# A change to a kernel

A Trainium2 kernel in Tile. Each change is traced through the code before it is run; then its result is given, and at the end why.

## The inputs

From the reference program:

~~~python
kernel_name = 'mk_xattn_ffn_d2_seqx_r4_e822e7'
~~~

The reference program's inputs, by name, type and shape:

~~~text
x: float32 [16, 512, 256]
ctx_1024: float32 [16, 64, 256]
mask_SxS2_bk0: bool [512, 64]
mask_BxS2_bk1: bool [16, 64]
L0_xattn_Wq: float32 [256, 256]
L0_xattn_bq: float32 [256]
L0_xattn_Wk: float32 [256, 256]
L0_xattn_bk: float32 [256]
L0_xattn_Wv: float32 [256, 256]
L0_xattn_bv: float32 [256]
L0_xattn_Wo: float32 [256, 256]
L0_xattn_bo: float32 [256]
L0_ffn_Wr: float32 [256, 8]
L0_ffn_br: float32 [8]
L0_ffn_W_up: float32 [4, 256, 682]
L0_ffn_b_up: float32 [4, 682]
L0_ffn_W_down: float32 [8, 682, 256]
L0_ffn_b_down: float32 [8, 256]
L1_xattn_wq: float32 [256, 256]
L1_xattn_bq: float32 [256]
L1_xattn_wk: float32 [256, 256]
L1_xattn_bk: float32 [256]
L1_xattn_wv: float32 [256, 256]
L1_xattn_bv: float32 [256]
L1_xattn_wo: float32 [256, 256]
L1_xattn_bo: float32 [256]
L1_ffn_Wg: float32 [8, 256, 256]
L1_ffn_Wu: float32 [8, 256, 256]
L1_ffn_Wd: float32 [8, 256, 256]
L1_ffn_Wr: float32 [256, 8]
L1_ffn_temperature: float32 [1]
~~~

## The kernel

This version passes the check below. Parts that the changes do not touch are left out, as marked.

~~~python
import math
from contextlib import ExitStack
import numpy as np
import concourse.bass as bass
import concourse.tile as tile
from concourse import mybir
from concourse.masks import make_identity
from concourse._compat import with_exitstack
F32 = mybir.dt.float32
F32R = mybir.dt.float32r
F16 = mybir.dt.float16
BF16 = mybir.dt.bfloat16
# ... lines 13 to 17 left out
PSUM = bass.MemoryType.PSUM
DRAM = bass.MemoryType.DRAM
P = 128
B, S, D = 16, 512, 256
SK = 64
H, HD = 16, 16
NP = H // 2
VW = 2 * HD + 2
NT = B * S
NJ = S // P
NC = D // P
NE = 8
CAP = NT // NE
# ... lines 31 to 34 left out
FLAST = FCH[-1][1]
ROW = D + NE
I1 = 256
EPS = 1e-5
NEG = -100000000.0
BIG = 1e30
# ... lines 41 to 46 stand in the diff
def bc(ap, axis, shape):
    return ap.unsqueeze(axis).to_broadcast(shape)
@with_exitstack
def xattn_moe_kernel(ctx: ExitStack, tc: tile.TileContext, a: dict, out: bass.AP):
    nc = tc.nc
    const = ctx.enter_context(tc.tile_pool(name="const", bufs=1))
    dram = ctx.enter_context(tc.tile_pool(name="dram", bufs=1, space=DRAM))
    x1_d = dram.tile([NT, D], F32, name="x1_d")
    h1_d = dram.tile([NT, ROW], F32, name="h1_d")
    w1_d = dram.tile([NE, P, 3 * 2 * NC * I1], F32, name="w1_d")
    k_d = [dram.tile([2, B, D, 2 * SK], F32, name=f"k_d{n}") for n in range(2)]
    q_d = [dram.tile([B, 2, D, S], F32, name=f"q_d{n}") for n in range(2)]
    nm_d = [dram.tile([B, 32, S], F32, name=f"nm_d{n}") for n in range(2)]
    ident = const.tile([P, P], F32, name="ident")
    make_identity(nc, ident)
    esh = const.tile([P, 1], F32, name="esh")
    nc.gpsimd.memset(esh, ESH)
    neg = const.tile([P, 1], F32, name="neg")
    nc.gpsimd.memset(neg, NEG)
    ones2 = const.tile([32, 2, SK], F32, name="ones2")
    nc.gpsimd.memset(ones2, 1.0)
    nc.gpsimd.affine_select(
        out=ones2, in_=ones2, pattern=[[-2, 2], [0, SK]], compare_op=ALU.is_ge,
        fill=0.0, base=0, channel_multiplier=1,
    )
    nc.gpsimd.affine_select(
        out=ones2, in_=ones2, pattern=[[2, 2], [0, SK]], compare_op=ALU.is_ge,
# ... lines 74 to 80 left out
    nc.vector.tensor_scalar(odd[:, 0:1], odd[:, 0:1], -1.0, 1.0, ALU.mult, ALU.add)
    users = {}
    def take(t, b):
        assert users.get(id(t)) is None, "still in use"
        users[id(t)] = b
    def leave(t):
        users[id(t)] = None
    def keyed(n, pool, nk, nv):
        lay[n]["kst"], lay[n]["vbd"] = [], []
        for i in range(nk):
            k = pool.tile([P, NP, 2 * SK], F32R, name=f"kst{i}")
            nc.vector.memset(k.bitcast(F32), 0.0)
            nc.vector.tensor_copy(
                k[KR:P], bc(ones2.rearrange("r i k -> r (i k)"), 1, [32, NP, 2 * SK])
            )
            lay[n]["kst"].append(k)
        for i in range(nv):
            v = pool.tile([P, NP, 3, VW], BF16, name=f"vbd{i}")
            nc.vector.memset(v, 0.0)
            nc.vector.memset(v[0:64, :, 0, HD : HD + 1], 1.0)
            nc.vector.memset(v[64:128, :, 0, VW - 1 : VW], 1.0)
            lay[n]["vbd"].append(v)
    lay = {}
    def layer(n, pool):
        w = {}
        for k in "qo":
            for s in "hl":
                w[k + s] = pool.tile([P, NC, D], F32R, name=f"w{k}{s}{n}")
        w["v3"] = pool.tile([P, B // 2, 3, D], BF16, name=f"v3{n}")
        w["bq"] = pool.tile([P, NC], F32, name=f"bq{n}")
        w["bo"] = pool.tile([P, D], F32, name=f"bo{n}")
        lay[n] = w
    def products(ps, pairs):
        last = len(pairs) - 1
        for i, ((lh, ll), (rh, rl)) in enumerate(pairs):
# ... lines 116 to 121 stand in the diff
        ve = wk.tile([P, NJ], F32, tag="ln_ve", name="ln_ve")
        rs = wk.tile([P, NJ], F32, tag="ln_rs", name="ln_rs")
        t = wk.tile([P, NJ], F32, tag="ln_t", name="ln_t")
        for j in range(NJ):
            nc.vector.bn_stats(st[:, j, :], x[:, j, :])
        for j in range(NJ):
            nc.vector.bn_aggr(mv[:, j, :], st[:, j, :])
        v = nc.vector
        v.tensor_scalar(ve, mv[:, :, 1], EPS, None, ALU.add)
        v.tensor_scalar(
            rs.bitcast(I32), ve.bitcast(I32), -0.5, float(0x5F3759DF), ALU.mult, ALU.add
        )
        for _ in range(3):
            v.scalar_tensor_tensor(t, rs, -0.5, rs, ALU.mult, ALU.mult)
            v.tensor_tensor(t, t, ve, ALU.mult)
            v.scalar_tensor_tensor(rs, t, 1.5, rs, ALU.add, ALU.mult)
        if act:
            v.scalar_tensor_tensor(t, mv[:, :, 0], -1.0, rs, ALU.mult, ALU.mult)
# ... lines 140 to 142 left out
                )
        else:
            for j in range(NJ):
                nc.vector.tensor_scalar(
                    h[:, j, :], x[:, j, :], mv[:, j, 0:1], rs[:, j : j + 1], ALU.subtract, ALU.mult
                )
# ... lines 149 to 170 stand in the diff
                for c in range(NC)
            ])
# ... lines 173 to 209 stand in the diff
                    nc.tensor.matmul(
                        sc[:, bass.ts(k, P)], lhsT=T[:KR, p, bass.ts(j, P)], rhs=kst[:KR, p, :],
                        start=True, stop=True,
                    )
# ... lines 214 to 229 stand in the diff
                ps[:32, bass.ts(j, P)], nm[:, j].rearrange("p i s q -> p (i s q)").bitcast(F32), ident
            )
        nmT = wk.tile([32, S], F32, tag="nmT", name="nmT")
        nc.scalar.copy(nmT, ps[:32, :])
        nc.sync.dma_start(out=nm_d[n][b], in_=nmT)
# ... lines 235 to 245 stand in the diff
            if n == 1:
                nc.vector.scalar_tensor_tensor(e, ps, 0.0, penT, ALU.min, ALU.add)
                nc.scalar.activation(e, e, AF.Exp, bias=esh)
            else:
# ... lines 250 to 312 stand in the diff
                    ((oT[0][:, 2 * k + c, :], oT[1][:, 2 * k + c, :]), (w["oh"][:, c, :], w["ol"][:, c, :]))
                    for c in range(NC)
# ... lines 315 to 323 stand in the diff
        nc.sync.dma_start(out=w["bq"], in_=a[f"bq{n}"])
        nc.vector.tensor_scalar(w["bq"], w["bq"], 0.25, None, ALU.mult)
        bk = sp.tile([P, NC], F32, name=f"bk{n}")
        nc.sync.dma_start(out=bk, in_=a[f"bk{n}"])
        bv = sp.tile([P, D], F32, name=f"bv{n}")
        nc.sync.dma_start(out=bv, in_=a[f"bv{n}"].partition_broadcast(P))
        cx = sp.tile([P, NC, B * SK], F32, tag="big", name="cx")
        nc.sync.dma_start(out=cx, in_=a["ctxT"].rearrange("(c p) k -> p c k", p=P))
        cT = [sp.tile([P, NC, B * SK], F32R, tag=f"cT{s}", name=f"cT{s}") for s in "hl"]
        def load(k, hi, lo, scale=1.0):
            t = sp.tile([P, NC, D], F32, tag="wst", name="wst", bufs=2)
            nc.sync.dma_start(out=t, in_=a[f"W{k}{n}"].rearrange("(c p) m -> p c m", p=P))
            nc.scalar.activation(hi, t, AF.Copy, scale=scale)
            nc.vector.scalar_tensor_tensor(lo, t, scale, hi, ALU.mult, ALU.subtract)
        wk_ = [sp.tile([P, NC, D], F32R, tag=f"wk{s}", name=f"wk{s}") for s in "hl"]
        wv_ = [sp.tile([P, NC, D], F32R, tag=f"wv{s}", name=f"wv{s}") for s in "hl"]
        load("k", *wk_)
        for c in range(NC):
            nc.scalar.copy(cT[0][:, c, :], cx[:, c, :])
            nc.vector.tensor_tensor(cT[1][:, c, :], cx[:, c, :], cT[0][:, c, :], ALU.subtract)
        load("q", w["qh"], w["ql"], 0.25)
        yield
        for m in range(NC):
            for half in range(2):
                cols = bass.ts(half, 512)
                ps = bank("k")
                products(ps, [
                    ((wk_[0][:, c, bass.ts(m, P)], wk_[1][:, c, bass.ts(m, P)]), (cT[0][:, c, cols], cT[1][:, c, cols]))
# ... lines 352 to 354 left out
                kf = sp.tile([P, 512], F32, tag="kf", name="kf", bufs=2)
                nc.scalar.activation(kf, ps, AF.Identity, bias=b1)
                kk = [sp.tile([P, 8, 2, SK], F32R, tag=f"kk{s}", name=f"kk{s}", bufs=2) for s in "hl"]
                for i in range(2):
                    o1 = odd[:, i : i + 1]
                    kv = kf.rearrange("p (b k) -> p b k", k=SK)
                    nc.scalar.activation(kk[0][:, :, i], kv, AF.Copy, scale=o1)
                    nc.vector.scalar_tensor_tensor(kk[1][:, :, i], kv, o1, kk[0][:, :, i], ALU.mult, ALU.subtract)
                for s in range(2):
                    nc.sync.dma_start(
                        out=k_d[n][s, bass.ts(half, 8), bass.ts(m, P)].rearrange("b p k -> p b k"),
                        in_=kk[s].rearrange("p b i k -> p b (i k)").bitcast(F32),
                    )
                yield
        load("v", *wv_)
        load("o", w["oh"], w["ol"])
        yield
        for t in range(B // 2):
            ps = bank("v")
            products(ps[:, :D], [
                ((cT[0][:, c, bass.ts(t, P)], cT[1][:, c, bass.ts(t, P)]), (wv_[0][:, c, :], wv_[1][:, c, :]))
                for c in range(NC)
            ])
            v = sp.tile([P, D], F32, tag="vv", name="vv", bufs=2)
            nc.vector.tensor_tensor(v, ps[:, :D], bv, ALU.add)
            nc.vector.tensor_copy(w["v3"][:, t, 0, :], v)
            nc.gpsimd.tensor_tensor(v, v, w["v3"][:, t, 0, :], ALU.subtract)
            nc.vector.tensor_copy(w["v3"][:, t, 1, :], v)
            nc.gpsimd.tensor_tensor(w["v3"][:, t, 2, :], v, w["v3"][:, t, 1, :], ALU.subtract)
            yield
    def copy_dve(o, i):
        nc.vector.tensor_copy(o, i)
    def copy_act(o, i):
        nc.scalar.copy(o, i)
    hp = ctx.enter_context(tc.tile_pool(name="hp", bufs=1))
    gates = hp.tile([P, NJ, NE, B], F32, name="gates")
    with tc.tile_pool(name="wa1", bufs=1) as w1, tc.tile_pool(name="pa", bufs=8, space=PSUM) as pa:
        stack = ctx.enter_context(ExitStack())
        def bank(name):
            return pa.tile([P, 512], F32, tag="bank", name=name)
        layer(0, w1)
        keyed(0, w1, 3, 2)
        with tc.tile_pool(name="setup0", bufs=1) as sp:
            for _ in prepare(0, sp, bank):
                pass
        wk = stack.enter_context(tc.tile_pool(name="wa", bufs=2))
        wr0 = w1.tile([P, NC, NE], F32, name="wr0")
        nc.sync.dma_start(out=wr0, in_=a["Wr0"].rearrange("(c p) e -> p c e", p=P))
# ... lines 403 to 426 stand in the diff
                    nc.tensor.matmul(
                        ps[:, bass.ts(j, NE)], lhsT=hT[:, c, bass.ts(j, P)], rhs=wr0[:, c, :],
                        start=(c == 0), stop=(c == NC - 1),
                    )
            z = wk.tile(sh, F32, tag="z", name="z")
            nc.vector.tensor_tensor(
                z, ps[:, : NJ * NE].rearrange("p (j e) -> p j e", e=NE), bc(br0, 1, sh), ALU.add
            )
            zs = wk.tile([P, NJ], F32, tag="zs", name="zs")
# ... lines 436 to 460 stand in the diff
            tc.tile_pool(name="pb", bufs=8, space=PSUM) as pb:
        def bank(name):
            return pb.tile([P, 512], F32, tag="bank", name=name)
        stackb = ctx.enter_context(ExitStack())
        grp = w1.tile([P, 8, 16], F32, name="grp")
# ... lines 466 to 474 left out
        bup = w1.tile([P, NE // 2, NF], F32, name="bup")
        nc.sync.dma_start(out=bup, in_=a["b_up"])
        def split_w(hi, lo, t):
            nc.scalar.copy(hi, t)
            nc.gpsimd.tensor_tensor(lo, t, hi, ALU.subtract)
        def load_up(g):
            w = [wp.tile([P, NC, F0], F32R, tag=f"wup{s}", name=f"wup{s}") for s in "hl"]
            for c in range(NC):
                t = wp.tile([P, F0], F32, tag="wst", name="wst")
                nc.sync.dma_start(out=t, in_=a["W_up"][g, bass.ts(c, P), :])
                split_w(w[0][:, c, :], w[1][:, c, :], t)
            return w
        def load_down(e):
            w = [wp.tile([P, NF, D], F32R, tag=f"wdn{s}", name=f"wdn{s}") for s in "hl"]
            full = (NF - 1) * FC
            t = wp.tile([P, NF, D], F32, tag="wst2", name="wst2", bufs=1)
# ... lines 491 to 501 left out
        posf = w1.tile([P, NJ, NE, B], F32, name="posf")
        with tc.tile_pool(name="tk", bufs=1) as tk, tc.tile_pool(name="setup1", bufs=1) as sp:
# ... lines 504 to 510 left out
            ps = bank("ps_g")
            for j in range(NJ):
                nc.tensor.transpose(ps[:, bass.ts(j, P)], gates[:, j].rearrange("p e b -> p (e b)"), ident)
            nc.vector.tensor_copy(v.rearrange("r p j -> r j p"), ps.rearrange("r (j p) -> r j p", j=NJ))
            v = v.rearrange("r p j -> r (p j)")
            def over_rows(m, x, name):
                t = bank(name)
                nc.tensor.matmul(t[:, 0:1], lhsT=m, rhs=x, start=True, stop=True)
                return t[:, 0:1]
            kv = prepare(1, sp, bank)
            thr = tk.tile([P, 1], I32, name="thr")
            nc.vector.memset(thr, 0)
            with tc.tile_pool(name="tk2", bufs=2) as t2:
                for bit in range(29, -1, -1):
                    cand = t2.tile([P, 1], I32, tag="cand", name="cand")
                    nc.vector.tensor_scalar(cand, thr, 1 << bit, None, ALU.bitwise_or)
                    ge = t2.tile([P, S], F32, tag="ge", name="ge")
                    cnt = t2.tile([P, 1], F32, tag="cnt", name="cnt")
                    nc.vector.tensor_scalar(
                        ge, v, cand.bitcast(F32), None, ALU.is_ge, ALU.add, accum_out=cnt
# ... lines 531 to 535 left out
                    if bit % 2 == 0:
                        next(kv, None)
            for _ in kv:
                pass
            thf = thr.bitcast(F32)
            gt = tk.tile([P, S], F32, name="gt")
            ngt = tk.tile([P, 1], F32, name="ngt")
            nc.vector.tensor_scalar(gt, v, thf, None, ALU.is_gt, ALU.add, accum_out=ngt)
            eq = tk.tile([P, S], F32, name="eq")
            nc.vector.tensor_scalar(eq, v, thf, None, ALU.is_equal)
            zero = tk.tile([P, S], F32, name="zero")
            nc.gpsimd.memset(zero, 0.0)
            run = tk.tile([P, S], F32, name="run")
            nc.vector.tensor_tensor_scan(run, eq, zero, 0.0, ALU.add, ALU.add)
            room = tk.tile([P, 1], F32, name="room")
            nc.vector.tensor_scalar(room, over_rows(same, ngt, "ps_gt"), -1.0, float(CAP), ALU.mult, ALU.add)
            nc.vector.tensor_tensor(room, room, over_rows(low, run[:, S - 1 : S], "ps_eq"), ALU.subtract)
            sel = tk.tile([P, S], F32, name="sel")
            nc.vector.scalar_tensor_tensor(sel, run, room, eq, ALU.is_le, ALU.mult)
            nc.vector.tensor_tensor(sel, sel, gt, ALU.add)
            run2 = tk.tile([P, S], F32, name="run2")
            nc.vector.tensor_tensor_scan(run2, sel, zero, 0.0, ALU.add, ALU.add)
            off = tk.tile([P, 1], F32, name="off")
            nc.vector.tensor_copy(off, over_rows(low, run2[:, S - 1 : S], "ps_off"))
            slot = tk.tile([P, P, NJ], F32, name="slot")
            nc.vector.scalar_tensor_tensor(
                slot.rearrange("r p j -> r (p j)"), run2, off, sel, ALU.add, ALU.mult
            )
            ps = bank("ps_s")
            for j in range(NJ):
                nc.tensor.transpose(ps[:, bass.ts(j, P)], slot[:, :, j], ident)
            nc.vector.tensor_copy(posf.rearrange("p j e b -> p (j e b)"), ps)
        flat = "p j e b -> p (j e b)"
        posi = w1.tile([P, NJ, NE, B], I32, name="posi")
        lo = w1.tile([P, NJ, NE, B], F16, name="lo")
        hi = w1.tile([P, NJ, NE, B], F16, name="hi")
        part = w1.tile([P, NJ * NE * B], I32, name="part")
# ... lines 573 to 577 left out
        iota = w1.tile([P, P], F16, name="iota")
# ... lines 579 to 586 left out
        blk = w1.tile([P, B], F32, name="blk")
        nc.gpsimd.iota(blk, [[4, B]], base=0, channel_multiplier=0, allow_small_or_imprecise_dtypes=True)
# ... lines 589 to 595 left out
        wk = stackb.enter_context(tc.tile_pool(name="wb", bufs=2))
        wm = stackb.enter_context(tc.tile_pool(name="wbm", bufs=1))
        def select(e):
# ... lines 599 to 626 left out
            idx = wk.tile([P, NS], I32, tag="idx", name="idx", bufs=3)
            nc.vector.scalar_tensor_tensor(idx, pid[:, :NS], 128.0, part, ALU.mult, ALU.add)
            toks = []
            for t in range(NS):
                tok = wk.tile([P, ROW], F32, tag="tok", name="tok", bufs=12)
                nc.gpsimd.indirect_dma_start(
                    out=tok, out_offset=None, in_=h1_d[:, :],
                    in_offset=bass.IndirectOffsetOnAxis(ap=idx[:, t : t + 1], axis=0),
                )
                toks.append(tok)
            return idx, toks
        mids = []
        for i in range(2):
# ... lines 640 to 643 left out
            mids.append((mh, ml))
        def split_expert(e):
            for i, k in enumerate(("Wg", "Wu", "Wd")):
# ... lines 647 to 653 left out
                nc.vector.scalar_tensor_tensor(w[:, 1], t, s, w[:, 0], ALU.mult, ALU.subtract)
# ... lines 655 to 658 left out
                yield
        def background():
            for e in range(NE):
                yield from split_expert(e)
        bg = background()
        chosen = {0: select(0)}
        for e in range(NE):
            if e + 1 < NE:
# ... lines 667 to 671 left out
            idx, toks = chosen.pop(e)
            wup, wdn = wups[g], wdns.pop(e)
            for half in range(CAP // 512):
                tT = [wk.tile([P, NC, 512], F32R, tag=f"tT{s}", name=f"tT{s}") for s in "hl"]
                for c in range(NC):
                    ps = bank("ps_tT")
                    for i in range(4):
                        nc.tensor.transpose(ps[:, bass.ts(i, P)], toks[4 * half + i][:, bass.ts(c, P)], ident)
                    split_ps(tT[0][:, c, :], tT[1][:, c, :], ps)
                mh, ml = mids[half]
                for f, (f0, fs) in enumerate(FCH):
                    ps = bank("ps_up")
# ... lines 684 to 687 left out
                    m = wk.tile([P, 512], F32, tag="m", name="m", bufs=3)
                    nc.scalar.activation(m[:fs], ps[:fs, :], AF.Silu, bias=bup[:fs, g, f : f + 1])
                    nc.scalar.copy(mh[:fs, f, :], m[:fs])
                    nc.vector.tensor_tensor(ml[:fs, f, :], m[:fs], mh[:fs, f, :], ALU.subtract)
                next(bg, None)
                for i in range(4):
                    t = 4 * half + i
                    ps = bank("ps_dn")
                    ks = [fs + 1 if f == NF - 1 else fs for f, (f0, fs) in enumerate(FCH)]
                    products(ps[:, :D], [
                        ((mh[:k, f, bass.ts(i, P)], ml[:k, f, bass.ts(i, P)]), (wdn[0][:k, f, :], wdn[1][:k, f, :]))
                        for f, k in enumerate(ks)
                    ])
                    y = wk.tile([P, D], F32, tag="y", name="y", bufs=4)
                    nc.vector.tensor_scalar(y, ps[:, :D], toks[t][:, D + e : D + e + 1], None, ALU.mult)
                    nc.gpsimd.indirect_dma_start(
                        out=x1_d[:, :],
                        out_offset=bass.IndirectOffsetOnAxis(ap=idx[:, t : t + 1], axis=0),
                        in_=y, in_offset=None, compute_op=ALU.add,
                    )
                next(bg, None)
        for _ in bg:
            pass
        stackb.close()
    with tc.tile_pool(name="wc", bufs=1) as wk, tc.tile_pool(name="wc1", bufs=1) as w1, \
            tc.tile_pool(name="pc", bufs=3, space=PSUM) as pc:
        def bank(name):
            return pc.tile([P, 512], F32, tag="bank", name=name)
        keyed(1, w1, 1, 1)
        wr16 = w1.tile([P, NC, 2 * NE], F32R, name="wr16")
        wrt = w1.tile([P, NC, NE], F32, name="wrt")
        nc.sync.dma_start(out=wrt, in_=a["Wr1"].rearrange("(c p) e -> p c e", p=P))
        nc.vector.tensor_copy(wr16[:, :, 0:NE], wrt)
        nc.vector.tensor_tensor(wr16[:, :, NE:], wrt, wr16[:, :, 0:NE], ALU.subtract)
        rtemp = w1.tile([P, 1], F32, name="rtemp")
        nc.sync.dma_start(out=rtemp, in_=a["temperature"].partition_broadcast(P))
        nc.vector.reciprocal(rtemp, rtemp)
        nc.vector.tensor_scalar(rtemp, rtemp, -1.0, None, ALU.mult)
        hq8 = w1.tile([P, NJ, SK], U8, name="hq8")
        nc.sync.dma_start(out=hq8, in_=a["mask_q"].rearrange("(p j) k -> p j k", j=NJ))
        hq = w1.tile([P, NJ, SK], F32, name="hq")
        nc.vector.tensor_scalar(hq, hq8, -1.0, 1.0, ALU.mult, ALU.add)
        hb8 = w1.tile([P, B, SK], U8, name="hb8")
# ... lines 731 to 734 left out
        hb = w1.tile([P, B, SK], BF16, name="hb")
        nc.vector.tensor_scalar(hb, hb8, -1.0, 1.0, ALU.mult, ALU.add)
        def hidden(wk, b):
            hi = wk.tile([P, NJ, SK], I32, tag="hid", name="hid")
            hf = wk.tile([P, NJ, SK], F32, tag="hidf", name="hidf")
            sh = [P, NJ, SK]
            nc.vector.tensor_tensor(hf, hq, bc(hb[:, b, :], 1, sh), ALU.max)
# ... lines 742 to 744 left out
            nc.vector.tensor_scalar(al, al, BIG, -BIG, ALU.mult, ALU.add)
            pen = wk.tile([P, NJ, 2, SK], F32, tag="pen", name="pen")
            for i in range(2):
                nc.gpsimd.tensor_tensor(pen[:, :, i, :], hf, bc(al, 2, sh), ALU.mult)
            return hi, pen
        before = w1.tile([P, NE, NE], F32, name="before")
        nc.gpsimd.memset(before, 1.0)
        nc.gpsimd.affine_select(
            out=before, in_=before, pattern=[[1, NE], [-1, NE]], compare_op=ALU.is_gt,
            fill=0.0, base=0, channel_multiplier=0,
# ... lines 755 to 761 stand in the diff
            nc.vector.tensor_scalar(inh, z, rtemp, 80.0, ALU.mult, ALU.min)
            nc.scalar.activation(inh, inh, AF.Exp)
            nc.vector.tensor_scalar(inh, inh, 1.0, None, ALU.add)
            nc.vector.reciprocal(inh, inh)
            zone = small("r_zone")
            nc.vector.tensor_scalar(zone, inh, GOLDEN_UPPER, None, ALU.is_le)
            nc.vector.scalar_tensor_tensor(zone, inh, GOLDEN_LOWER, zone, ALU.is_ge, ALU.mult)
            dist = small("r_dist")
            nc.vector.tensor_scalar(dist, inh, GOLDEN_CENTER, None, ALU.subtract)
            nc.vector.scalar_tensor_tensor(dist, dist, -1.0, dist, ALU.mult, ALU.max)
            wt = wk.tile(sh, F32, tag="r_w", name="r_w", bufs=2)
            nc.scalar.activation(wt, dist, AF.Exp, scale=-1.0 / 0.1)
# ... lines 774 to 787 stand in the diff
            sums = small("r_sum", [P, NJ])
            def normalise(t):
                nc.vector.tensor_reduce(sums, t, AX.X, ALU.add)
                nc.vector.tensor_scalar(sums, sums, 1e-8, None, ALU.max)
# ... lines 792 to 821 stand in the diff
                nc.tensor.matmul(
                    ps[:NE, :], lhsT=wr16[:, c, :NE], rhs=hT[1][:, c, :], start=False, stop=(c == NC - 1)
# ... lines 824 to 830 stand in the diff
            zv = ps[:, : NJ * 2 * NE].rearrange("p (j s e) -> p s j e", s=2, e=NE)
# ... lines 832 to 839 stand in the diff
            nc.sync.dma_start(
                out=w.rearrange("p m s c i -> p (m s c i)").bitcast(F32), in_=w1_d[e]
# ... lines 842 to 863 stand in the diff
                        js = bass.ts(2 * jj + k, P)
                        products(ps[:, bass.ts(k, D)], [
                            ((hh[i][0][:, js], hh[i][1][:, js]), (w[:, 2, 0, i, :], w[:, 2, 1, i, :]))
                            for i in range(NC)
                        ])
                    for k in range(2):
                        j = 2 * jj + k
                        nc.vector.scalar_tensor_tensor(
# ... lines 872 to 878 stand in the diff
                    gu = []
                    for m in range(2):
                        ps = pc.tile([P, 512], F32, tag="gu", name="gu", bufs=3)
                        products(ps, [
                            ((w[:, m, 0, c, bass.ts(i, P)], w[:, m, 1, c, bass.ts(i, P)]), (hT[0][:, c, :], hT[1][:, c, :]))
                            for c in range(NC)
                        ])
                        gu.append(ps)
                    th = wk.tile([P, S], F32, tag="th", name="th", bufs=2)
                    nc.scalar.activation(th, gu[0], AF.Tanh, scale=0.5)
                    nc.vector.scalar_tensor_tensor(th, th, 1.0, gu[0], ALU.add, ALU.mult)
                    nc.vector.tensor_tensor(th, th, gu[1], ALU.mult)
                    hs = [wk.tile([P, S], F32R, tag=f"hh{s}", name=f"hh{s}", bufs=4) for s in "hl"]
# ... lines 892 to 906 stand in the diff
def kernel(**inputs):
    import concourse.bacc as bacc
    from concourse.bass_utils import run_bass_kernel_spmd
    i = {k: np.asarray(v) for k, v in inputs.items()}
    host = {
        "x": i["x"],
        "ctxT": i["ctx_1024"].reshape(B * SK, D).T,
# ... lines 914 to 916 left out
    for n in range(2):
        for k in "qkvo":
            host[f"W{k}{n}"] = i[f"L0_xattn_W{k}"] if n == 0 else i[f"L1_xattn_w{k}"].T
# ... lines 920 to 923 left out
    bup = np.zeros((NE // 2, P, NF), np.float32)
    for f, (f0, fs) in enumerate(FCH):
# ... lines 926 to 935 left out
    out = nc.dram_tensor("out_0", (B, S, D), F32, kind="ExternalOutput").ap()
# ... lines 937 to 940 left out
~~~

## The check

Each version is built for the chip and then run in the instruction-level simulator with its race detector on. The run must end, and the outputs must be finite and agree with the reference within bounds. A version can fail by a data race, a semaphore race, a deadlock, NaN or inf, wrong values, a read of memory that it has not written, or a refusal by the build. The simulator fills memory that was never written with NaN and refuses most reads of bytes that still belong to an earlier tile. Tile gives a tile its slot at its first write; tiles of one tag take their slots in the order in which the code first writes them, while other ready work may be reordered; a deadlock over slots is found when the kernel is built. The race detector takes semaphore waits and drains, with what follows from them, as order. Queue order serves between TensorE's matmuls and transposes, except in the row-tile case below; on another engine it does not order a compute instruction's write after an earlier compute instruction's read, whatever the distance. It also counts as data races, when nothing orders them, two engines on one PSUM bank and 32-partition quadrant, reads included; two matmuls from different row tiles of one tiling mode into one bank and quadrant; and two Pool instructions in which different Q7 cores both read or both write the same 16 partitions, the cores being counted from each operand's start partition. A wait on an engine's compute instruction covers its earlier compute instructions. Most reads of SBUF or PSUM bytes last written under another tensor's name are refused, padding included.

## Change 1, to the kernel above

~~~diff
--- before.py
+++ after.py
@@ -41,6 +41,17 @@
 KR = 96
 KM = 4
 ESH = 15 * math.log(2.0)
+LAG1, START1 = 80, 114
+TIMES1 = {
+    "ln": (4, 1), "hT": (12, 1), "q": (16, 2), "kst": (19, 1), "sc": (30, 1.5), "pen": (42, 1), "nm": (45, 1),
+    "vbd": (52, 1), "sT": (53, 1.5), "av": (68, 1.5), "ln2": (84, 1), "h2T": (94, 1), "zT": (99, 1), "z": (102, 1),
+    "route": (105, 2),
+}
+LAG0 = 19
+TIMES0 = {
+    "ln": (4, 1), "hT": (12, 1), "q": (16, 1), "kst": (19, 1), "sc": (27, 1), "nm": (38, 1), "vbd": (44, 1),
+    "sT": (45, 1), "av": (57, 1), "ln2": (68, 1), "h2T": (75, 1), "r": (79, 1),
+}
 GOLDEN_CENTER = 1.0 / math.e
 GOLDEN_LOWER = 0.5 - math.log(4.0 / 3.0)
 GOLDEN_UPPER = 0.5
@@ -116,6 +127,14 @@
             nc.tensor.matmul(ps, lhsT=lh, rhs=rl, start=(i == 0), stop=False)
             nc.tensor.matmul(ps, lhsT=ll, rhs=rh, start=False, stop=False)
             nc.tensor.matmul(ps, lhsT=lh, rhs=rh, start=False, stop=(i == last))
+    def clock(times):
+        now = [0]
+        def at(name, i=0):
+            t0, step = times[name]
+            while now[0] < t0 + i * step:
+                now[0] += 1
+                yield True
+        return at
     def layernorm(wk, x, h, act):
         st = wk.tile([P, NJ, 6], F32, tag="ln_st", name="ln_st")
         mv = wk.tile([P, NJ, 2], F32, tag="ln_mv", name="ln_mv")
@@ -149,22 +168,23 @@
     def split_ps(hi, lo, ps):
         nc.scalar.copy(hi, ps)
         nc.vector.tensor_tensor(lo, ps, hi, ALU.subtract)
-    def attention(n, b, wk, bank, acc, opt):
+    def attention(n, b, wk, bank, acc, opt, at):
         w = lay[n]
+        kst, vbd = w["kst"][b % len(w["kst"])], w["vbd"][b % len(w["vbd"])]
+        yield from at("ln")
         h = wk.tile([P, NJ, D], F32, tag="h", name="h", bufs=1)
         layernorm(wk, acc, h, opt["act"])
         nc.gpsimd.tensor_tensor(acc, acc, bc(w["bo"], 1, [P, NJ, D]), ALU.add)
-        for _ in range(opt["gaps"][0]):
-            yield
         hT = [wk.tile([P, NC, S], F32R, tag=f"hT{s}", name=f"hT{s}", bufs=1) for s in "hl"]
         for c in range(NC):
+            yield from at("hT", c)
             ps = bank("hT")
             for j in range(NJ):
                 nc.tensor.transpose(ps[:, bass.ts(j, P)], h[:, j, bass.ts(c, P)], ident)
             split_ps(hT[0][:, c, :], hT[1][:, c, :], ps)
-            yield
         q = [wk.tile([P, NC, S], F32R, tag=f"q{s}", name=f"q{s}", bufs=1) for s in "hl"]
         for m in range(NC):
+            yield from at("q", m)
             ps = bank("q")
             products(ps, [
                 ((w["qh"][:, c, bass.ts(m, P)], w["ql"][:, c, bass.ts(m, P)]), (hT[0][:, c, :], hT[1][:, c, :]))
@@ -173,37 +193,25 @@
             bq = w["bq"][:, m : m + 1]
             nc.scalar.activation(q[0][:, m, :], ps, AF.Identity, bias=bq)
             nc.vector.scalar_tensor_tensor(q[1][:, m, :], ps, bq, q[0][:, m, :], ALU.add, ALU.subtract)
-            if m == NC - 1:
-                for s in range(2):
-                    nc.sync.dma_start(
-                        out=q_d[n][b, s].rearrange("(m p) t -> p m t", p=P), in_=q[s].bitcast(F32)
-                    )
-            yield
+        for s in range(2):
+            nc.sync.dma_start(out=q_d[n][b, s].rearrange("(m p) t -> p m t", p=P), in_=q[s].bitcast(F32))
         T = wk.tile([P, NP, S], F32R, tag="T", name="T", bufs=opt["T"])
-        kst, vbd = w["kst"][b % len(w["kst"])], w["vbd"][b % len(w["vbd"])]
+        for i, s in enumerate((0, 1, 0)):
+            nc.sync.dma_start(
+                out=T[bass.ts(i, 32)].bitcast(F32), in_=q_d[n][b, s].rearrange("(q r) t -> r q t", r=32)
+            )
+        yield from at("kst")
         take(kst, b)
         for i, s in enumerate((0, 0, 1)):
             nc.sync.dma_start(
                 out=kst[bass.ts(i, 32)].bitcast(F32), in_=k_d[n][s, b].rearrange("(q r) k -> r q k", r=32)
             )
-        for i, s in enumerate((0, 1, 0)):
-            nc.sync.dma_start(
-                out=T[bass.ts(i, 32)].bitcast(F32), in_=q_d[n][b, s].rearrange("(q r) t -> r q t", r=32)
-            )
-        hidden, penT = None, None
-        if n == 1:
-            hidden, pen = opt["hidden"](wk, b)
-            ps = bank("pen")
-            for j in range(NJ):
-                nc.tensor.transpose(ps[:, bass.ts(j, P)], pen[:, j].rearrange("p i k -> p (i k)"), ident)
-            penT = wk.tile([P, S], F32, tag="penT", name="penT")
-            nc.scalar.copy(penT, ps)
-        for _ in range(opt["gaps"][1]):
-            yield
+        hidden = opt["hidden"](wk, b) if n == 1 else None
         mx = wk.tile([P, NJ, H], F32, tag="mx", name="mx")
         nm = wk.tile([P, NJ, 2, 2, NP], F32R, tag="nm", name="nm")
         for j in range(NJ):
             for g in range(2):
+                yield from at("sc", 2 * j + g)
                 sc = bank("sc")
                 for k in range(4):
                     p = 4 * g + k
@@ -214,16 +222,26 @@
                 scv = sc.rearrange("p (h k) -> p h k", k=SK)
                 if n == 1:
                     nc.vector.copy_predicated(
-                        scv, bc(hidden[:, j, :], 1, [P, 8, SK]), bc(neg, 2, [P, 8, SK])
+                        scv, bc(hidden[0][:, j, :], 1, [P, 8, SK]), bc(neg, 2, [P, 8, SK])
                     )
                 nc.vector.tensor_reduce(mx[:, j, bass.ts(g, 8)], scv, AX.X, ALU.max)
-                yield
         for i in range(2):
             m = mx.rearrange("p j (q i) -> p i j q", i=2)[:, i]
             nc.vector.tensor_scalar(nm[:, :, i, 0, :], m, -1.0, None, ALU.mult)
         for i in range(2):
             m = mx.rearrange("p j (q i) -> p i j q", i=2)[:, i]
             nc.vector.scalar_tensor_tensor(nm[:, :, i, 1, :], m, -1.0, nm[:, :, i, 0, :], ALU.mult, ALU.subtract)
+        penT = None
+        if n == 1:
+            yield from at("pen")
+            ps = bank("pen")
+            for j in range(NJ):
+                nc.tensor.transpose(
+                    ps[:, bass.ts(j, P)], hidden[1][:, j].rearrange("p i k -> p (i k)"), ident
+                )
+            penT = wk.tile([P, S], F32, tag="penT", name="penT")
+            nc.scalar.copy(penT, ps)
+        yield from at("nm")
         ps = bank("nm")
         for j in range(NJ):
             nc.tensor.transpose(
@@ -235,11 +253,16 @@
         nc.sync.dma_start(
             out=T[KR : KR + KM].bitcast(F32), in_=nm_d[n][b].rearrange("(r q) t -> r q t", q=NP)
         )
-        for _ in range(opt["gaps"][2]):
-            yield
-        eh = wk.tile([P, NP, S], F16, tag="eh", name="eh")
-        el = wk.tile([P, NP, S], F16, tag="el", name="el")
+        yield from at("vbd")
+        take(vbd, b)
+        rows = bass.ts(b % 2, SK)
+        vsrc = w["v3"][rows, b // 2].rearrange("k t (q i d) -> k i q t d", i=2, d=HD)
+        nc.vector.tensor_copy(vbd[0:64, :, :, 0:HD], vsrc[:, 0])
+        nc.vector.tensor_copy(vbd[64:128, :, :, HD + 1 : VW - 1], vsrc[:, 1])
+        eh = wk.tile([P, NP, S], F16, tag="eh", name="eh", bufs=opt["e"])
+        el = wk.tile([P, NP, S], F16, tag="el", name="el", bufs=opt["e"])
         for p in range(NP):
+            yield from at("sT", p)
             ps = bank("sT")
             nc.tensor.matmul(ps, lhsT=kst[: KR + KM, p, :], rhs=T[: KR + KM, p, :], start=True, stop=True)
             e = wk.tile([P, S], F32, tag="e", name="e", bufs=3)
@@ -250,63 +273,54 @@
                 nc.scalar.activation(e, ps, AF.Exp, bias=esh)
             opt["copy_e"](eh[:, p, :], e)
             nc.gpsimd.tensor_tensor(el[:, p, :], e, eh[:, p, :], ALU.subtract)
-            if p == 4:
-                take(vbd, b)
-                rows = bass.ts(b % 2, SK)
-                vsrc = w["v3"][rows, b // 2].rearrange("k t (q i d) -> k i q t d", i=2, d=HD)
-                nc.vector.tensor_copy(vbd[0:64, :, :, 0:HD], vsrc[:, 0])
-                nc.vector.tensor_copy(vbd[64:128, :, :, HD + 1 : VW - 1], vsrc[:, 1])
-            yield
         leave(kst)
-        yield
-        for jj in range(NJ // 2):
-            o = wk.tile([P, 2, D], F32, tag="o", name="o")
-            for k in range(2):
-                j = 2 * jj + k
-                js = bass.ts(j, P)
-                ov = o[:, k, :].rearrange("p (h d) -> p h d", d=HD)
-                if opt["wide"]:
-                    for g in range(2):
-                        av = bank("av")[:, : 4 * 3 * VW].rearrange("p (q w) -> p q w", q=4)
-                        for i in range(4):
-                            p = 4 * g + i
-                            vb = vbd[:, p].rearrange("k t w -> k (t w)")
-                            nc.tensor.matmul(av[:, i], lhsT=eh[:, p, js], rhs=vb, start=True, stop=False)
-                            nc.tensor.matmul(
-                                av[:, i, : 2 * VW], lhsT=el[:, p, js], rhs=vb[:, : 2 * VW], start=False, stop=True
-                            )
-                        avv = av.rearrange("p q (t i d) -> p t q i d", t=3, i=2)
-                        rc = wk.tile([P, 8], F32, tag="rc", name="rc")
-                        og = ov[:, bass.ts(g, 8), :]
-                        og4 = og.rearrange("p (q i) d -> p q i d", i=2)
-                        nc.vector.reciprocal(rc.rearrange("p (q i) -> p q i", i=2), avv[:, 0, :, :, HD])
-                        nc.vector.tensor_copy(og4, avv[:, 2, :, :, :HD])
-                        nc.vector.tensor_tensor(og4, avv[:, 1, :, :, :HD], og4, ALU.add)
-                        nc.vector.tensor_tensor(og4, avv[:, 0, :, :, :HD], og4, ALU.add)
-                        nc.vector.tensor_tensor(og, og, bc(rc, 2, [P, 8, HD]), ALU.mult)
-                        yield
-                else:
-                    av = bank("av")
-                    for p in range(NP):
-                        terms = [(eh, 2), (el, 1), (eh, 1), (el, 0), (eh, 0)]
-                        for i, (t, v) in enumerate(terms):
-                            nc.tensor.matmul(
-                                av[:, bass.ts(p, VW)], lhsT=t[:, p, js], rhs=vbd[:, p, v, :],
-                                start=(i == 0), stop=(i == len(terms) - 1),
-                            )
-                    avv = av[:, : H * (HD + 1)].rearrange("p (h d) -> p h d", d=HD + 1)
-                    rc = wk.tile([P, H], F32, tag="rc", name="rc")
-                    nc.vector.reciprocal(rc, avv[:, :, HD])
-                    nc.vector.tensor_tensor(ov, avv[:, :, 0:HD], bc(rc, 2, [P, H, HD]), ALU.mult)
-                    yield
-            yield
+        os = [wk.tile([P, 2, D], F32, tag="o", name="o", bufs=2) for _ in range(NJ // 2)]
+        def values(j):
+            js = bass.ts(j, P)
+            ov = os[j // 2][:, j % 2, :].rearrange("p (h d) -> p h d", d=HD)
+            if opt["wide"]:
+                for g in range(2):
+                    av = bank("av")[:, : 4 * 3 * VW].rearrange("p (q w) -> p q w", q=4)
+                    for i in range(4):
+                        p = 4 * g + i
+                        vb = vbd[:, p].rearrange("k t w -> k (t w)")
+                        nc.tensor.matmul(av[:, i], lhsT=eh[:, p, js], rhs=vb, start=True, stop=False)
+                        nc.tensor.matmul(
+                            av[:, i, : 2 * VW], lhsT=el[:, p, js], rhs=vb[:, : 2 * VW], start=False, stop=True
+                        )
+                    avv = av.rearrange("p q (t i d) -> p t q i d", t=3, i=2)
+                    rc = wk.tile([P, 8], F32, tag="rc", name="rc", bufs=2)
+                    og = ov[:, bass.ts(g, 8), :]
+                    og4 = og.rearrange("p (q i) d -> p q i d", i=2)
+                    nc.vector.reciprocal(rc.rearrange("p (q i) -> p q i", i=2), avv[:, 0, :, :, HD])
+                    nc.vector.tensor_copy(og4, avv[:, 2, :, :, :HD])
+                    nc.vector.tensor_tensor(og4, avv[:, 1, :, :, :HD], og4, ALU.add)
+                    nc.vector.tensor_tensor(og4, avv[:, 0, :, :, :HD], og4, ALU.add)
+                    nc.vector.tensor_tensor(og, og, bc(rc, 2, [P, 8, HD]), ALU.mult)
+            else:
+                av = bank("av")
+                for p in range(NP):
+                    terms = [(eh, 2), (el, 1), (eh, 1), (el, 0), (eh, 0)]
+                    for i, (t, v) in enumerate(terms):
+                        nc.tensor.matmul(
+                            av[:, bass.ts(p, VW)], lhsT=t[:, p, js], rhs=vbd[:, p, v, :],
+                            start=(i == 0), stop=(i == len(terms) - 1),
+                        )
+                avv = av[:, : H * (HD + 1)].rearrange("p (h d) -> p h d", d=HD + 1)
+                rc = wk.tile([P, H], F32, tag="rc", name="rc", bufs=2)
+                nc.vector.reciprocal(rc, avv[:, :, HD])
+                nc.vector.tensor_tensor(ov, avv[:, :, 0:HD], bc(rc, 2, [P, H, HD]), ALU.mult)
+        oTs = {}
+        def turned(jj):
             ps = bank("oT")
             for k in range(2):
                 for c in range(NC):
-                    nc.tensor.transpose(ps[:, bass.ts(2 * k + c, P)], o[:, k, bass.ts(c, P)], ident)
-            oT = [wk.tile([P, 2 * NC, P], F32R, tag=f"oT{s}", name=f"oT{s}") for s in "hl"]
+                    nc.tensor.transpose(ps[:, bass.ts(2 * k + c, P)], os[jj][:, k, bass.ts(c, P)], ident)
+            oT = [wk.tile([P, 2 * NC, P], F32R, tag=f"oT{s}", name=f"oT{s}", bufs=2) for s in "hl"]
             split_ps(oT[0].rearrange("p a t -> p (a t)"), oT[1].rearrange("p a t -> p (a t)"), ps)
-            yield
+            oTs[jj] = oT
+        def projected(jj):
+            oT = oTs.pop(jj)
             ps = bank("o")
             for k in range(2):
                 products(ps[:, bass.ts(k, D)], [
@@ -315,9 +329,13 @@
                 ])
             av2 = acc[:, 2 * jj : 2 * jj + 2, :].rearrange("p j d -> p (j d)")
             nc.vector.tensor_tensor(av2, ps, av2, ALU.add)
-            if jj == NJ // 2 - 1:
+        for i, (f, x) in enumerate((
+            (values, 0), (values, 1), (values, 2), (turned, 0), (values, 3), (projected, 0), (turned, 1), (projected, 1)
+        )):
+            yield from at("av", i)
+            f(x)
+            if i == 4:
                 leave(vbd)
-            yield
     def prepare(n, sp, bank):
         w = lay[n]
         nc.sync.dma_start(out=w["bo"], in_=a[f"bo{n}"].partition_broadcast(P))
@@ -403,24 +421,24 @@
         br0 = w1.tile([P, NE], F32, name="br0")
         nc.sync.dma_start(out=br0, in_=a["br0"].partition_broadcast(P))
         sh = [P, NJ, NE]
-        opt0 = {"act": True, "copy_e": copy_act, "wide": False, "T": 3, "gaps": (2, 6, 5)}
+        opt0 = {"act": True, "copy_e": copy_act, "wide": False, "T": 2, "e": 2}
         def block(b):
+            at = clock(TIMES0)
             acc = wk.tile([P, NJ, D], F32, tag="acc", name="acc", bufs=5)
             nc.sync.dma_start(out=acc, in_=a["x"][b].rearrange("(p j) d -> p j d", j=NJ))
-            yield from attention(0, b, wk, bank, acc, opt0)
+            yield from attention(0, b, wk, bank, acc, opt0, at)
+            yield from at("ln2")
             nc.sync.dma_start(out=x1_d[bass.ts(b, S), :].rearrange("(p j) d -> p j d", j=NJ), in_=acc)
             h1 = wk.tile([P, NJ, ROW], F32, tag="h1", name="h1", bufs=1)
             layernorm(wk, acc, h1[:, :, 0:D], True)
-            yield
-            yield
-            yield
             hT = wk.tile([P, NC, S], F32, tag="h1T", name="h1T", bufs=1)
             for c in range(NC):
+                yield from at("h2T", c)
                 ps = bank("h1T")
                 for j in range(NJ):
                     nc.tensor.transpose(ps[:, bass.ts(j, P)], h1[:, j, bass.ts(c, P)], ident)
                 nc.scalar.copy(hT[:, c, :], ps)
-                yield
+            yield from at("r")
             ps = bank("r")
             for j in range(NJ):
                 for c in range(NC):
@@ -436,25 +454,18 @@
             nc.vector.tensor_reduce(zs, z, AX.X, ALU.max)
             nc.gpsimd.tensor_tensor(z, z, bc(zs, 2, sh), ALU.subtract)
             nc.scalar.activation(z, z, AF.Exp)
-            yield
             zr = wk.tile([P, NJ], F32, tag="zr", name="zr")
             nc.vector.tensor_reduce(zr, z, AX.X, ALU.add)
             nc.vector.reciprocal(zr, zr)
             nc.gpsimd.tensor_tensor(h1[:, :, D:ROW], z, bc(zr, 2, sh), ALU.mult)
             nc.gpsimd.tensor_tensor(gates[:, :, :, b], z, bc(zr, 2, sh), ALU.mult)
             nc.sync.dma_start(out=h1_d[bass.ts(b, S), :].rearrange("(p j) d -> p j d", j=NJ), in_=h1)
-            yield
-        def pipeline(gens, lag):
-            active, tick = [], 0
-            gens = list(gens)
-            while gens or active:
-                if gens and tick % lag == 0:
-                    active.append(gens.pop(0))
-                for g in list(active):
-                    if next(g, "end") == "end":
-                        active.remove(g)
-                tick += 1
-        pipeline([block(b) for b in range(B)], 12)
+        active, todo, tick = [], [block(b) for b in range(B)], 0
+        while todo or active:
+            if todo and tick % LAG0 == 0:
+                active.append(todo.pop(0))
+            active = [g for g in active if next(g, None) is not None]
+            tick += 1
         stack.close()
     layer(1, ctx.enter_context(tc.tile_pool(name="lay1", bufs=1)))
     with tc.tile_pool(name="wb1", bufs=1) as w1, tc.tile_pool(name="wbw", bufs=2) as wp, \
@@ -755,7 +766,7 @@
         )
         sh = [P, NJ, NE]
         sh4 = [P, NJ, NE, NE]
-        def routing(z):
+        def routing(z, at):
             def small(name, shape=sh):
                 return wk.tile(shape, F32, tag=name, name=name)
             inh = small("r_inh")
@@ -774,14 +785,14 @@
             fb = small("r_fb")
             nc.scalar.activation(fb, dist, AF.Exp, scale=-1.0 / 0.3)
             nc.gpsimd.tensor_tensor(wt, wt, zone, ALU.mult)
-            yield
+            yield from at("route", 0)
             c1, c2 = small("r_c1", sh4), small("r_c2", sh4)
             other, own = bc(fb, 2, sh4), bc(fb, 3, sh4)
             nc.vector.tensor_tensor(c1, other, own, ALU.is_gt)
             nc.vector.tensor_tensor(c2, other, own, ALU.is_equal)
             nc.gpsimd.tensor_tensor(c2, c2, bc(before, 1, sh4), ALU.mult)
             nc.gpsimd.tensor_tensor(c1, c1, c2, ALU.add)
-            yield
+            yield from at("route", 1)
             rank = small("r_rank")
             nc.vector.tensor_reduce(rank, c1, AX.X, ALU.add)
             nc.vector.scalar_tensor_tensor(fb, rank, 1.5, fb, ALU.is_lt, ALU.mult)
@@ -792,30 +803,31 @@
                 nc.vector.reciprocal(sums, sums)
                 nc.vector.tensor_tensor(t, t, bc(sums, 2, sh), ALU.mult)
             normalise(fb)
-            yield
+            yield from at("route", 2)
             none = small("r_none", [P, NJ])
             nc.vector.tensor_reduce(none, wt, AX.X, ALU.add)
             nc.vector.tensor_scalar(none, none, 1e-8, None, ALU.is_lt)
             nc.vector.tensor_tensor(fb, fb, bc(none, 2, sh), ALU.mult)
             nc.vector.tensor_tensor(wt, wt, fb, ALU.add)
             normalise(wt)
-            yield
             return wt
-        opt1 = {"act": False, "copy_e": copy_act, "wide": True, "hidden": hidden, "T": 1, "gaps": (2, 6, 5)}
+        opt1 = {"act": False, "copy_e": copy_act, "wide": True, "hidden": hidden, "T": 1, "e": 1}
         def attended(b, res):
             acc = wk.tile([P, NJ, D], F32, tag="acc", name="acc", bufs=3)
             nc.sync.dma_start(out=acc, in_=x1_d[bass.ts(b, S), :].rearrange("(p j) d -> p j d", j=NJ))
-            yield from attention(1, b, wk, bank, acc, opt1)
-            h3 = wk.tile([P, NJ, D], F32, tag="h", name="h3")
+            at = clock(TIMES1)
+            yield from attention(1, b, wk, bank, acc, opt1, at)
+            yield from at("ln2")
+            h3 = wk.tile([P, NJ, D], F32, tag="h", name="h3", bufs=1)
             layernorm(wk, acc, h3, False)
-            yield
             hT = [wk.tile([P, NC, S], F32R, tag=f"h3T{s}", name=f"h3T{s}", bufs=2) for s in "hl"]
             for c in range(NC):
+                yield from at("h2T", c)
                 ps = bank("h3T")
                 for j in range(NJ):
                     nc.tensor.transpose(ps[:, bass.ts(j, P)], h3[:, j, bass.ts(c, P)], ident)
                 split_ps(hT[0][:, c, :], hT[1][:, c, :], ps)
-                yield
+            yield from at("zT")
             ps = bank("zT")
             for c in range(NC):
                 nc.tensor.matmul(ps[: 2 * NE, :], lhsT=wr16[:, c, :], rhs=hT[0][:, c, :], start=(c == 0), stop=False)
@@ -824,7 +836,7 @@
                 )
             zT = wk.tile([2 * NE, S], F32, tag="zT", name="zT")
             nc.scalar.copy(zT, ps[: 2 * NE, :])
-            yield
+            yield from at("z")
             ps = bank("z")
             for j in range(NJ):
                 nc.tensor.transpose(ps[:, bass.ts(j, 2 * NE)], zT[:, bass.ts(j, P)], ident[: 2 * NE, : 2 * NE])
@@ -832,8 +844,7 @@
             z = wk.tile(sh, F32, tag="z", name="z")
             nc.vector.tensor_copy(z, zv[:, 1])
             nc.vector.tensor_tensor(z, zv[:, 0], z, ALU.add)
-            yield
-            wt = yield from routing(z)
+            wt = yield from routing(z, at)
             res[b] = (acc, hT, wt)
         def weights(e):
             w = wk.tile([P, 3, 2, NC, I1], F32R, tag="wexp", name="wexp", bufs=2)
@@ -842,22 +853,27 @@
             )
             return w
         res = {}
-        for _ in attended(0, res):
-            pass
-        NSTEP = 66
+        todo, active = list(range(B)), []
+        tick = [-START1]
+        def advance(k):
+            stop = tick[0] + k
+            while tick[0] < stop:
+                while todo and tick[0] >= LAG1 * todo[0] - START1:
+                    active.append(attended(todo.pop(0), res))
+                active[:] = [g for g in active if next(g, None) is not None]
+                tick[0] += 1
+        advance(START1)
         w = weights(0)
         for b in range(B):
+            while b not in res:
+                advance(1)
             acc, hT, wt = res.pop(b)
-            nxt = attended(b + 1, res) if b + 1 < B else iter(())
-            state = [0.0]
-            def advance(k):
-                state[0] += k
-                while state[0] >= 1:
-                    state[0] -= 1
-                    next(nxt, None)
-            pend = None
-            def down(pend):
-                hh, w, e = pend
+            due = [LAG1 * b]
+            def step(k):
+                due[0] += k * LAG1 / (NE * 6)
+                if due[0] > tick[0]:
+                    advance(due[0] - tick[0])
+            def down(hh, w, e):
                 for jj in range(NJ // 2):
                     ps = pc.tile([P, 512], F32, tag="dn", name="dn", bufs=2)
                     for k in range(2):
@@ -872,7 +888,8 @@
                             acc[:, j, :], ps[:, bass.ts(k, D)], wt[:, j, e : e + 1], acc[:, j, :],
                             ALU.mult, ALU.add,
                         )
-                    advance(NSTEP / 32)
+                    step(1)
+            pend = None
             for e in range(NE):
                 hh = []
                 for i in range(NC):
@@ -892,15 +909,13 @@
                     nc.scalar.copy(hs[0], th)
                     nc.gpsimd.tensor_tensor(hs[1], th, hs[0], ALU.subtract)
                     hh.append(hs)
-                    advance(NSTEP / 32)
+                    step(2)
                 if pend is not None:
-                    down(pend)
+                    down(*pend)
                 pend = (hh, w, e)
                 if e + 1 < NE or b + 1 < B:
                     w = weights((e + 1) % NE)
-            down(pend)
-            for _ in nxt:
-                pass
+            down(*pend)
             nc.sync.dma_start(out=out[b].rearrange("(p j) d -> p j d", j=NJ), in_=acc)
 def _columns(v):
     return np.ascontiguousarray(np.asarray(v).reshape(NC, P).T)
~~~

### Trace

1. The diff, hunk by hunk.
- Constants: `LAG1, START1 = 80, 114`, `LAG0 = 19`, and the tables `TIMES1` and `TIMES0`.
- `clock`: a per-block counter `now`; `at(name, i)` yields until that time.
- `attention`, first part: the gaps become `at` calls, the q store moves after the m loop, and T loads precede the kst take. `hidden` becomes a pair.
- `attention`, middle: the pen transpose moves to `at("pen")`, vbd filling moves before the sT loop, and eh/el take `bufs=opt["e"]`.
- `attention`, end: `values`, `turned` and `projected` replace the jj loop, with `o`, `rc`, `oT` at bufs=2.
- Layer 0: `opt0` has T 3 to 2 and e 2; `block` uses `TIMES0`; the driver starts a block every 19 ticks.
- Layer 1: `routing` takes `at`; h3 keeps tag `h`, bufs=1; the driver `advance` holds several `attended` generators and starts one every 80 ticks; `step` paces it from the expert loop.

2. Does the clock drift? `while now[0] < t0 + i * step: now[0] += 1; yield True` makes one yield per unit. A generator first entered at tick s runs an event of time t at tick s + ceil(t). At "ln", t=4, four yields come first and the code runs at s+4. The drivers call `next(g, None)` once per active generator per tick; `True` is never None, so a generator leaves only when it ends. No drift.

3. Layer 0 take/leave. There are three kst: taken at 19, left after sT 7 at 45+7=52; the next user of the same kst starts 57 later, taking it at 76. There are two vbd: taken at 44, left at av i=4, time 61; the next user is at 44+38=82. The assertion `users.get(id(t)) is None` holds for b=0, a middle b and b=15.

4. Layer 0 rotating tiles at lag 19.
- T, bufs=2: first written at 17, last read at 52; block b+2 writes at 55.
- eh/el, bufs=2: 45 to 61; b+2 at 83.
- h, bufs=1: 4 to 13; the next at 23. hT: 12 to 17; next 31.
- h1, bufs=1: 68 to 79; next 87. h1T: 75 to 79; next 94.
- acc, bufs=5: 0 to 68; b+5 at 95.
- o, bufs=2: 57 to 63; the next block at 76.
Each old tile's last use is emitted before the new tile's first write, so these waits all point backward.

5. New values code. Is anything read before it is written? `os[0]` is written by values 0 and 1, then `turned(0)`; `os[1]` by values 2 and 3, then `turned(1)`. `projected(0)` follows `turned(0)` at i=5, and `projected(1)` is last. vbd is left at i=4, which is values 3, its final reader. In wide form av takes 4·3·34=408 columns, inside the 512 of a bank. The Trainium skill's page on PSUM says a starting matmul clears bits over the bank's zero region, not data; each i finishes its group before the next i starts, so nothing is lost.

6. PSUM in layer 1: tag `bank` has 3 slots, `gu` 3 and `dn` 2, which makes 8 banks. T rows: the three loads give rows 0 to 95, the nm load rows 96 to 99, and sT reads `[: KR + KM]`, 100 rows. All are written. `hidden[1]` is pen and is read at 42 after the gpsimd writes at 19; the pair is indexed correctly.

7. Layer 1 take/leave at lag 80. There is one kst: taken at 19, left at ceil(53+10.5)=64; the next take is at 99. There is one vbd: taken at 52, left at 68+6=74; next at 132. T with bufs=1: 18 to 64, next 98. eh: 53 to 74, next 133. These close.

8. Layer 1 tag `h`, bufs=1, has two users per block. `h = wk.tile(..., tag="h", name="h", bufs=1)` is written at 4 and read by transposes at 12 and 13. `h3 = wk.tile(..., tag="h", name="h3", bufs=1)` is written at 84 and read by transposes at `at("h2T", c)`, 94 and 95. Block b+1 starts 80 ticks later, so its h is written at 84 on block b's clock: the same tick. Which comes first? `active` keeps starting order, so block b's h3 is emitted first and block b+1's h second.
With real numbers: block 0 starts at tick -114 and block 1 at 80-114=-34. At tick -30 h3(0) is written, then h(1). This happens inside `advance(START1)`, before the expert loop.

9. Is that only a delay? h(1) needs the single slot, so it waits for the release of h3(0), which needs the h3T transposes of block 0. Those are emitted at ticks -20 and -19. Block 1's hT transposes, which read h(1), are emitted at -22 and -21, ahead of them. Could the h3T transposes simply be picked first? Both go to tag `bank`: `ps = bank("hT")` of block 1 precedes `ps = bank("h3T")` of block 0 in code order, and tiles of one tag are first written in that order. So:
- h3T bank (block 0) waits for the first write of the hT bank (block 1);
- that write is a transpose of h(1);
- h(1) waits for the slot of h3(0);
- h3(0) is released only after the h3T transposes.
That is a closed cycle. Free banks do not help, since the constraint is the order of first writes.

10. Did the removed code avoid this? Block 0's `attended` ran to its end, then only `attended(b + 1)` was in flight, and `for _ in nxt: pass` drained it. Two attended blocks never overlapped, so h3(b) was always read before h(b+1) was written. The new lag of 80 against a block longer than 95 ticks removes that separation.

11. Remaining places. acc in layer 1, bufs=3: block b's acc is held through its experts, while b+1 and b+2 load theirs. Block b+3 starts at 80(b+3)-114=80b+126, after the experts of b end near 80b+80. `step` reaches due = 80b + 80 because each expert makes 2·2+2·1=6 units and 8 experts make 48. h3T with bufs=2 is held through the experts: block b+2 writes at 80b+160-114+94=80b+140, after them. Space growth in layer 1 is o +2 KiB, oT +4 KiB and rc 32 bytes; the total cannot be formed from the printed lines.

12. Weighing. Layer 0 timing and the take/leave checks close. The shared single slot `h` in layer 1 forms a cycle with the order of `bank` tiles at the first overlap of blocks 0 and 1, on every schedule that keeps the tag order. The forecast is a slot deadlock found at build time.

Verdict before the run: it deadlocks (chance of passing: 5 in 100).

### Result

The version deadlocked.

~~~text
DeadlockException: Deadlock detected!
Tile wexp_13654 (needed by I-13655, InstDMACopy from kernel.py::851) is waiting for a slot of tag 'wexp' (without tag= or offset=, a tile's tag is its name) of pool 'wc' (bufs=2); all of that tag's slots are held by wexp_13477, wexp_13551.
Tile acc_15211 (needed by I-15212, InstDMACopy from kernel.py::817) is waiting for a slot of tag 'acc' (without tag= or offset=, a tile's tag is its name) of pool 'wc' (bufs=3); all of that tag's slots are held by acc_12875, acc_13268, acc_14110.
Tile hid_14391 (needed by I-14394, InstTensorCopy from kernel.py::753) is waiting for a slot of tag 'hid' (without tag= or offset=, a tile's tag is its name) of pool 'wc' (bufs=1); all of that tag's slots are held by hid_13397.
Tile hidf_15493 (needed by I-15494, InstTensorTensor from kernel.py::752) is waiting for a slot of tag 'hidf' (without tag= or offset=, a tile's tag is its name) of pool 'wc' (bufs=1); all of that tag's slots are held by hidf_14392.
Tile pen_14398 (needed by I-14399, InstTensorTensor from kernel.py::759) is waiting for a slot of tag 'pen' (without tag= or offset=, a tile's tag is its name) of pool 'wc' (bufs=1); all of that tag's slots are held by pen_13404.
Tile h_13301 (needed by I-13326, InstTensorScalarPtr from kernel.py::165) is waiting for a slot of tag 'h' (without tag= or offset=, a tile's tag is its name) of pool 'wc' (bufs=1); all of that tag's slots are held by h3_13270.
If the tiles on a line above must be live at the same time, raise bufs= for their tag or give some of them another tag.
  line 952, in kernel: with tile.TileContext(nc) as tc:
~~~

## Trying a fix

Steps 8 and 9 found this fault: `h_13301`, block 1's `h`, waits for the one slot of tag `h`, held by `h3_13270` of block 0. The `wexp`, `acc`, `hid`, `hidf` and `pen` lines are later waits. Moving `ln2` past tick 93 separates both users without new space.

~~~diff
--- before.py
+++ after.py
@@ -42,9 +42,9 @@
 KM = 4
 ESH = 15 * math.log(2.0)
-LAG1, START1 = 80, 114
+LAG1, START1 = 80, 124
 TIMES1 = {
     "ln": (4, 1), "hT": (12, 1), "q": (16, 2), "kst": (19, 1), "sc": (30, 1.5), "pen": (42, 1), "nm": (45, 1),
-    "vbd": (52, 1), "sT": (53, 1.5), "av": (68, 1.5), "ln2": (84, 1), "h2T": (94, 1), "zT": (99, 1), "z": (102, 1),
-    "route": (105, 2),
+    "vbd": (52, 1), "sT": (53, 1.5), "av": (68, 1.5), "ln2": (94, 1), "h2T": (104, 1), "zT": (109, 1), "z": (112, 1),
+    "route": (115, 2),
 }
 LAG0 = 19
~~~

On block b's clock, the next block's `h` lives from 84 to 93, `h3` from 94 to 105, and the following `h` starts at 164, so every wait on the slot points backward. With `START1` at 124, block b+3 loads `acc` at 80b+116, after the experts of b end near 80b+80; `h3T` returns at 80b+140. No tile grows. A race hidden by the deadlock remains possible, but the printed lifetimes close. Chance of passing: 87 in 100.

The patched version passed the check.

The run confirms that retiming cures the deadlock and that the space suffices. It was not run on a chip. The lag of 80 and the single slot stay. Given up is an earlier `h3`: routing ends at 119 instead of 109. The margin is one tick, 93 against 94. `START1` at 124 was not tested alone; `while b not in res:` would also have waited for block 0.

## Why change 1 failed

The deciding rule is the check's own: tiles of one tag are first written in the order in which the code writes them. Here it fixes the order of the PSUM banks, so a transpose that is ready cannot pass an earlier one that waits for the single slot of tag `h`.

Before the change, `for _ in attended(0, res):` for block 0 and `for _ in nxt:` for the later ones finished each attended block before another began, which protected the shared tag.

On a chip. The build stops while the instructions are being ordered, so no program exists and nothing reaches a chip.

The trace in hindsight. Step 9 decided it, by closing the cycle between the one-slot tag and the bank order; steps 8 and 10 supply the equal tick and the lost separation, and both hold.

Step 11 left the space total open. The patched version settles it for the printed change, since it alters only times and no tile, and it passed the check.

To carry over. When a change lets successive blocks overlap, list every pair of tile uses that take the same slot of a tag across blocks, however many slots the tag has, and compare the order of their first writes and last reads with the order in which the same instructions take slots of another shared tag, such as the PSUM banks.
